# A change to a kernel

A Trainium2 kernel in raw Bass. Each change is traced through the code before it is run; then its result is given, and at the end why.

## The inputs

From the reference program:

~~~python
kernel_name = 'mk_vit_tower_cls_d1_tok_img1024_r4_911b40'
~~~

The reference program's inputs, by name, type and shape:

~~~text
x: float32 [32, 3, 256, 256]
cls_tok: float32 [1, 1, 256]
L0_tok_scharr: float32 [2, 1, 3, 3]
L0_attn_W1: float32 [256, 1024]
L0_attn_b1: float32 [1024]
L0_attn_W2: float32 [256, 256]
L0_attn_b2: float32 [256]
L0_attn_gamma: float32 [256]
L0_attn_beta: float32 [256]
L0_ffn_r1_w: float32 [128, 262]
L0_ffn_r1_b: float32 [128]
L0_ffn_r2_w: float32 [32, 128]
L0_ffn_w_up: float32 [32, 1024, 256]
L0_ffn_w_down: float32 [32, 256, 512]
L0_ffn_a_up: float32 [16, 256, 256]
L0_ffn_a_down: float32 [16, 256, 128]
~~~

## The kernel

This version passes the check below. Parts that the changes do not touch are left out, as marked.

~~~python
from contextlib import ExitStack
import numpy as np
import concourse.bass as bass
from concourse import mybir
P = 128
C3 = 3
D = 256
R = 256
S = R + 1
H = 16
DH = D // H
NE = 32
HID = 128
# ... lines 14 to 20 left out
GRAY = (0.2989, 0.587, 0.114)
CAP_FACTOR = 1.25
OOB = 1 << 20
GW = 260
HB = 36
GSZ = GW * (R - 32 + HB)
GTOT = -(-2 * GSZ // P) * P
AW = R + 2
# ... lines 29 to 50 left out
def constants(nb):
    c = np.zeros((P, NC_), np.float32)
    p = np.arange(P)
    c[:, CI:CI + 128] = np.eye(128)
    for dy in range(3):
        for r in range(32):
            c[[HB * dx + r + dy for dx in range(3)], CSH + dy * 32 + r] = 1
# ... lines 58 to 72 left out
    c[:, CIE:CIE + 32] = np.arange(32) - 64
# ... lines 74 to 83 left out
    c[:, CEM:CEM + 96] = (nb * S + S + p)[:, None] + np.tile(np.arange(3) * P, NE)[None, :]
    c[:, CIO:CIO + 128] = np.arange(128)
# ... lines 86 to 91 left out
def build(nc, x, cls_rows, w1, b1uv, b1qk, w2, b2, gb, taps, r1w, r1s, r1b, r2w, wexp, consts, out,
          NB=32, CAP=321):
    f32, f32r, bf16, i32 = mybir.dt.float32, mybir.dt.float32r, mybir.dt.bfloat16, mybir.dt.int32
    ALU, ACT, AX = mybir.AluOpType, mybir.ActivationFunctionType, mybir.AxisListType
# ... lines 96 to 100 left out
    with ctx:
        names = set()
        def sb(name, shape, dt=f32):
            return ctx.enter_context(nc.sbuf_tensor(name, shape, dt))
        def sem(name):
            assert name not in names
            names.add(name)
            return ctx.enter_context(nc.semaphore(name))
# ... lines 109 to 111 left out
        pre_dram = dram("pre_dram", [NB, P, R])
        gray_dram = dram("gray_dram", [GTOT])
# ... lines 114 to 122 left out
        def s1(name, shape, dt=f32):
            return ph1.enter_context(nc.sbuf_tensor(name, shape, dt))
# ... lines 125 to 127 left out
        r1st = s1("r1st", [96, HID])
        band = s1("band", [3 * HB, 2, 32])
# ... lines 130 to 134 left out
        cls_s = [s1(f"cls_s{i}", [64, R], f32r) for i in range(2)]
# ... lines 136 to 139 left out
        halo = [s1(f"halo{i}", [3 * HB, 8, R]) for i in range(2)]
# ... lines 141 to 143 left out
        mv = {k: s1("mv" + k, [P, 2, 2]) for k in "azhx"}
        ve = {k: s1("ve" + k, [P, 2]) for k in "azh"}
        rs = {k: s1("rs" + k, [P, 2]) for k in "azh"}
        spare = s1("spare", [1, 1])
        sq = s1("sq", [P, 2, 2])
        ps_all = ctx.enter_context(nc.psum_tensor("ps_s", [P, 2, 2, 2, D], f32))
        ps_s = [ps_all[:, i] for i in range(2)]
        ps_av = [ctx.enter_context(nc.psum_tensor(f"ps_av{i}", [P, 512], f32)) for i in range(2)]
        ps_f = [ctx.enter_context(nc.psum_tensor(f"ps_f{i}", [P, 512], f32)) for i in range(2)]
        def wait(eng, s, value):
            if isinstance(value, int) and value <= 0:
                return
            eng.wait_ge(s, value)
        def mm3(o, lhs, rhs, first, last):
            lh, ll = lhs
            rh, rl = rhs
# ... lines 160 to 165 stand in the diff
        w2f = stage[:, 2048:2560].rearrange("p (k n) -> p k n", k=2)
        r1f = stage[:, 2560:2816].rearrange("p (k n) -> p k n", k=2)
        tapf = stage[0:3 * HB, 2816:2822]
        gbf = stage[:, 2834:2838]
        b2f = stage[:, 2840:3096]
        betaf = stage[:, 3096:3352].rearrange("p (k n) -> p k n", k=2)
        w2g = stage[:, 3352:3864].rearrange("p (k n) -> p k n", k=2)
        clsf = stage[:, 4248:4504]
        clsn = stage[:, 4504:4760]
        clst = stage[:, 4760:5016].rearrange("p (k n) -> p k n", k=2)
        qkcf = stage[:, 5016:5144].rearrange("p (m n) -> p m n", m=4)
        vcf = stage[:, 5656:6168]
# ... lines 178 to 184 stand in the diff
                (cst[:, :], consts), (w1f, w1.rearrange("(k p) n -> p k n", p=P)), (w2f, w2.rearrange("(k p) n -> p k n", p=P)),
                (r1f, r1w.rearrange("(k p) n -> p k n", p=P)), (tapf, taps), (gbf, gb), (b2f, b2), (clsf, cls_rows),
                (b1uv_sb[:, :], b1uv), (b1qk_sb[:, :], b1qk), (r1b_c[:, :], r1b), (r2w_sb[:, :], r2w),
            ]
            @block.sync
# ... lines 190 to 202 stand in the diff
                nc.gpsimd.memset(r1st[:, :], 0.0).then_inc(su_pool, 1)
                nc.gpsimd.memset(stt[:, :], 0.0)
                nc.gpsimd.memset(stats8[:, :, :], 0.0)
                nc.gpsimd.memset(n05[:, 0:2], -0.5)
                nc.gpsimd.memset(n05[:, 2:6], 0.5)
                nc.gpsimd.memset(cw[:, :, :], 0.0)
                nc.gpsimd.memset(vcf, 0.0).then_inc(su_pool, 1)
                pool.wait_ge(su_dve, 3)
                pool.wait_ge(su_pool, 2)
                nc.gpsimd.tensor_tensor(rs["z"][:, 0:1], ve["z"][:, 0:1], n05[:, 0:1], ALU.pow).then_inc(su_pool, 1)
            @block.vector
            def _(dve):
                tally = [0]
                def link(ins):
# ... lines 217 to 224 stand in the diff
                link(nc.vector.tensor_copy(w1s[:, 0, :, :], w1f))
                dve.wait_ge(su_pool, 3)
                link(nc.vector.tensor_scalar(clsn, clsf, mv["z"][:, 0, 0:1], rs["z"][:, 0:1], ALU.subtract, ALU.mult))
                for kt in range(2):
# ... lines 229 to 234 stand in the diff
                nc.vector.tensor_tensor(w2s[:, 1, :, :], w2g, w2s[:, 0, :, :].bitcast(f32), ALU.subtract)
                for dy in range(3):
                    for f in range(2):
                        shift = cst[0:3 * HB, CSH + 32 * dy:CSH + 32 * dy + 32]
                        tap = tapf[:, f * 3 + dy:f * 3 + dy + 1]
                        if dy == 0:
                            last = nc.vector.tensor_scalar(band[:, f, :], shift, tap, None, ALU.mult)
                        else:
# ... lines 243 to 250 stand in the diff
                dve.wait_ge(su_act, 1)
                dve.wait_ge(su_pool, 2)
                for t in range(2):
                    nc.vector.memset(ps_av[t][:, :], 0.0)
                for a in range(2):
                    nc.vector.tensor_scalar(cw[:, a, :], cst[:, CMK:CMK + 32], qkcf[:, 2 + a, 0:1], None, ALU.mult)
                    nc.vector.tensor_scalar(cw[:, 2 + a, 0:8], cst[:, CQM:CQM + 8], qkcf[:, a, 0:1], None, ALU.mult)
                    nc.vector.tensor_scalar(bk4[:, 2 * a:2 * a + 2], b1qk_sb[:, 2:4], cst[:, CE2 + a:CE2 + a + 1], None, ALU.mult)
                link(nc.vector.tensor_tensor(
                    vcf[0:64, :].rearrange("p (e c x) -> p e c x", e=2, c=8)[:, :, :, 0:DH],
                    cst[0:64, CMV:CMV + 512].rearrange("p (e c x) -> p e c x", e=2, c=8)[:, :, :, 0:DH],
                    uvc[0:64, 256:512].rearrange("p (c e d) -> p e c d", e=2, d=DH), ALU.mult))
                link(nc.vector.tensor_copy(vc[:, :], vcf[0:64, :]))
                nc.vector.scalar_tensor_tensor(vc[:, :], vc[:, :].bitcast(f32), cst[0:64, CLV:CLV + 1], vcf[0:64, :], ALU.mult, ALU.add)
                dve.wait_ge(r1s_loaded, 16)
                nc.vector.tensor_scalar(r1st[:, :], r1st[:, :], cst[0:96, CRS:CRS + 1], None, ALU.mult)
                dve.wait_ge(su_act, 2)
                link(nc.vector.tensor_tensor(ccv[0:32, :].rearrange("p (h d) -> p h d", d=DH),
                                             uvc[0:32, 256:512].rearrange("p (h d) -> p h d", d=DH),
                                             sccf[0:32, :].unsqueeze(2).to_broadcast([32, H, DH]), ALU.mult))
            @block.tensor
            def _(pe):
                pe.wait_ge(su_dve, 5)
# ... lines 274 to 280 stand in the diff
                                                clst[:, kt, 0:32], start=kt == 0, stop=kt == 1)
                last.then_inc(su_pe, 1)
                for kt in range(2):
                    nc.tensor.matmul(ps_f[1][:, :], clst[:, kt, :], w1f[:, kt, 0:512], start=kt == 0, stop=kt == 1)
                for kt in range(2):
                    last = nc.tensor.matmul(ps_av[0][:, 0:256], betaf[:, kt, :], w2f[:, kt, :], start=kt == 0, stop=kt == 1)
                last.then_inc(su_pe, 1)
                pe.wait_ge(su_dve, 14)
                for a in range(2):
                    last = nc.tensor.matmul(ps_av[1][0:32, 8 * a:8 * a + 8], qkcf[:, a, :], cw[:, a, 0:8], start=True, stop=True)
# ... lines 291 to 307 stand in the diff
        h0b = [h0b_all[:, i] for i in range(4)]
        xn = s1("xn", [P, 2, D])
        xt = s1("xt", [P, 2, 2, D], f32r)
        q2 = [s1(f"q2{i}", [P, 2, D]) for i in range(2)]
        k2 = [s1(f"k2{i}", [P, 2, 2, D]) for i in range(2)]
        uv_all = s1("uv", [P, 2, 2, 512])
        uv = [uv_all[:, i] for i in range(2)]
        at = s1("at", [P, 4, 4, 2, AW])
        clf = s1("clf", [P, R])
        avs = s1("avs", [P, 4, AW])
        y = s1("y", [P, 2, D])
        z = s1("z", [P, 2, D])
        zt = s1("zt", [P, 2, 2, D], f32r)
        h2 = s1("h2", [P, 2, D])
        xf = s1("xf", [P, 2, D])
# ... lines 323 to 330 stand in the diff
        clt_ps, clt_out = sem("clt_ps"), sem("clt_out")
        cls_kept, avt_ps, y_done = (sem(n) for n in ("cls_kept", "avt_ps", "y_done"))
        stat_z, ve_z, rs_z, z_done, zt_ps, zt_hi, zt_done, w2_ps, h2_done, h2_out = (sem(n) for n in ("stat_z", "ve_z", "rs_z", "z_done", "zt_ps", "zt_hi", "zt_done", "w2_ps", "h2_done", "h2_out"))
        stat_h, ve_h, rs_h, xf_done, xf_out, axf_done = (sem(n) for n in ("stat_h", "ve_h", "rs_h", "xf_done", "xf_out", "axf_done"))
        stat_x, mean_sq, var_sq, sq_root, st_done, st_ps, xft_ps, xft_hi, xft_done, stt_done, r1_ps, pre_done = (sem(n) for n in ("stat_x", "mean_sq", "var_sq", "sq_root", "st_done", "st_ps", "xft_ps", "xft_hi", "xft_done", "stt_done", "r1_ps", "pre_done"))
        pre_out = sem("pre_out")
# ... lines 337 to 342 stand in the diff
        UNITS = ["B0", "A0", "E", "D0", "D1", "G0", "B1", "D2", "A1", "D3", "B2", "B3", "B4", "D4"]
        LAG = {"E": 0, "G": -2, "D": -1, "B": 1, "A": 2}
        READ = {"B0": (xt_done, 1, 1), "E": (cls_act, 1, 1), "D0": (y_done, 2, 1), "D1": (y_done, 2, 2),
                "A0": (abs_done, 2, 1), "G0": (pre_done, 1, 1), "B1": (qk_act, 2, 1), "D2": (zt_done, 1, 1),
                "B2": (qk_act, 2, 2), "A1": (abs_done, 2, 2), "D3": (h2_done, 1, 1),
                "B3": (uv_sum, 2, 1), "B4": (uv_sum, 2, 2), "D4": (xft_done, 1, 1)}
        def bank_free(pe, n, unit):
            k = UNITS.index(unit) - 2
            for _ in range(14):
                step, u = (n, UNITS[k]) if k >= 0 else (n - 1, UNITS[k + 14])
                m = step + LAG[u[0]]
                if has(m):
                    s, per, ev = READ[u]
                    pe.wait_ge(s, m * per + ev)
                    return
                k -= 2
                if k < -14:
                    return
        def bank(unit):
            return ps_f[UNITS.index(unit) % 2]
        images = ExitStack()
        block = images.enter_context(nc.Block())
        @block.tensor
# ... lines 366 to 372 stand in the diff
                        last = nc.tensor.matmul(bank(unit)[32 * j:32 * j + 32, 256 * f:256 * f + 256], band[:, f, :],
                                                halo[r % 2][:, 4 * hf + j, :], start=True, stop=True)
                last.then_inc(conv_done, 1)
            def transposes(n, unit, src, ready, value, done):
                pe.wait_ge(ready, value)
                bank_free(pe, n, unit)
                for hf in range(2):
                    for kt in range(2):
                        last = nc.tensor.transpose(bank(unit)[:, kt * 256 + hf * 128:kt * 256 + hf * 128 + 128],
                                                   src[:, hf, kt * 128:kt * 128 + 128], ident)
                last.then_inc(done, 1)
            def proj_qk(n, m, kind, unit):
                bank_free(pe, n, unit)
                if kind == 0:
                    pe.wait_ge(xt_done, m + 1)
                for a in range(2):
# ... lines 389 to 401 left out
            def cls_scores(n, r, m):
                bank_free(pe, n, "E")
                for a in range(2):
                    nc.tensor.matmul(bank("E")[32 * a:32 * a + 32, 0:R], cw[:, a, :], q2[r % 2][:, a, :], start=True, stop=True)
                for e in range(2):
                    for a in range(2):
                        last = nc.tensor.matmul(bank("E")[64 + 32 * a:96 + 32 * a, 0:R], cw[:, 2 + a, :], k2[r % 2][:, e, a, :],
# ... lines 409 to 425 left out
            def weighted(n, r, m, t):
# ... lines 427 to 433 left out
                for kt in range(2):
                    for j in range(4):
                        h = 8 * a + 2 * j + e
                        last = nc.tensor.matmul(o[32 * j:32 * j + 16, 0:R + 1], uv[r % 2][:, kt, 256 + h * 16:256 + h * 16 + 16],
                                                at[:, t, j, kt, 0:R + 1], start=kt == 0, stop=kt == 1)
# ... lines 439 to 457 left out
            def router_pre(n, e):
# ... lines 459 to 463 left out
                nc.tensor.matmul(o, r1st[:, :], stt[:, :], start=False, stop=True).then_inc(r1_ps, 1)
# ... lines 465 to 526 left out
        def _(act):
            def body(n, r):
                a, b, c, d, e, gm = n + 2, n + 1, n, n - 1, n - 2, n + 3
                def silu_scores(t):
                    act.wait_ge(scores, 4 * c + t + 1)
                    wait(act, av_ps, 4 * (c - 1) + t + 1)
                    for i in range(2):
                        nc.scalar.activation(at[:, t, 2 * i:2 * i + 2, :, 0:R].rearrange("p j k q -> p (j k) q"),
                                             ps_s[i][:, :, :, :].rearrange("p j k q -> p (j k) q"), ACT.Silu).then_inc(attn, 1)
                def abs_edges(hf):
                    act.wait_ge(conv_done, 2 * a + hf + 1)
                    wait(act, h0_done, 2 * a + hf - 1)
                    nc.scalar.activation(edge[:, hf, :, :].rearrange("p f q -> p (f q)"), bank(("A0", "A1")[hf])[:, :], ACT.Abs).then_inc(abs_done, 1)
# ... lines 540 to 545 left out
                def silu_k():
                    act.wait_ge(qk_ps, 2 * b + 2)
                    for t in range(2):
                        for par in range(2):
                            last = nc.scalar.activation(k2[(r + 1) % 2][:, par, t, :], bank("B2")[:, 256 * t:256 * t + 256], ACT.Silu,
                                                        bias=bk4[:, 2 * par + t:2 * par + t + 1], scale=cst[:, CE2 + par:CE2 + par + 1])
# ... lines 552 to 557 left out
                def av_copy(t):
# ... lines 559 to 562 left out
                    nc.scalar.activation(avs[:, t, 0:R + 1], ps_av[t % 2][:, 0:R + 1], ACT.Copy).then_inc(av_out, 1)
                def turned_hi(dst, unit, ready, read, free, m, done):
                    act.wait_ge(ready, m + 1)
                    wait(act, read, free)
                    nc.scalar.activation(dst[:, 0, :, :].rearrange("p k t -> p (k t)"), bank(unit)[:, :], ACT.Copy).then_inc(done, 1)
                if has(b):
                    turned_hi(xt, "B0", xt_ps, uv_ps, 2 * b, b, xt_hi)
                if has(c):
                    silu_scores(0)
                if has(a):
                    abs_edges(0)
                if has(c):
                    act.wait_ge(cls_ps, c + 1)
                    wait(act, clt_ps, c)
                    wait(act, cls_ready, c)
                    wait(act, avt_ps, 2 * (c - 1))
                    nc.scalar.activation(clf[:, :], bank("E")[:, 0:R], ACT.Silu)
                    nc.scalar.activation(cls_s[r % 2][:, :], bank("E")[0:64, 0:R], ACT.Silu).then_inc(cls_act, 1)
                    silu_scores(1)
                    act.wait_ge(clt_ps, c + 1)
# ... lines 583 to 593 stand in the diff
                    act.wait_ge(r1_ps, e + 1)
                    wait(act, pre_out, 16 * e)
                    nc.scalar.activation(pre[:, :], bank("G0")[:, 0:256], ACT.Copy).then_inc(pre_done, 1)
                if has(c):
                    av_copy(0)
                if has(d):
                    turned_hi(zt, "D2", zt_ps, w2_ps, d, d, zt_hi)
                if has(c):
                    silu_scores(2)
                if has(a):
                    abs_edges(1)
                if has(c):
                    av_copy(1)
                if has(b):
                    silu_k()
                if has(c):
# ... lines 610 to 625 left out
        def _(dve):
# ... lines 627 to 644 left out
            def body(n, r):
                a, b, c, d, e, gm = n + 2, n + 1, n, n - 1, n - 2, n + 3
                def edges(hf):
                    dve.wait_ge(abs_done, 2 * a + hf + 1)
                    if hf == 0:
                        wait(dve, h0b_done, a)
                    nc.vector.tensor_tensor(h0[:, hf, :], edge[:, hf, 0, :], edge[:, hf, 1, :], ALU.add).then_inc(h0_done, 1)
# ... lines 652 to 660 left out
                    wait(dve, uv_act, 2 * b + hf - 1)
                    nc.vector.tensor_tensor(uvp[:, hf, :], bank(("B3", "B4")[hf])[:, :], b1uv_sb[:, :], ALU.add).then_inc(uv_sum, 1)
                if has(b):
                    turned_lo(xt, bank("B0")[:, :], xt_hi, b, xt_done)
                if has(a):
                    edges(0)
                if has(c):
                    dve.wait_ge(cls_act, c + 1)
                    nc.vector.scalar_tensor_tensor(cls_s[r % 2][:, :], cls_s[r % 2][:, :].bitcast(f32), cst[0:64, CLC:CLC + 1], clf[0:64, :],
                                                   ALU.mult, ALU.add).then_inc(cls_ready, 1)
                if has(d):
                    gated(0)
                    gated(1)
                if has(e):
                    dve.wait_ge(st_ps, e + 1)
                    nc.vector.tensor_copy(stt[0:NST, :], bank("G0")[0:NST, 256:512]).then_inc(stt_done, 1)
# ... lines 677 to 694 stand in the diff
                    dve.wait_ge(h0b_done, d + 1)
                    wait(dve, h2_out, 32 * d)
                    nc.vector.tensor_tensor(h2[:, :, :], bank("D3")[:, :].rearrange("p (a q) -> p a q", a=2), h0b[(r - 1) % 4][:, :, :],
                                            ALU.add).then_inc(h2_done, 1)
                    dve.wait_ge(h2_done, d + 1)
                    norm_stats(h2, "h", bnh, stat_h, ve_h, LN_EPS, d)
                if has(a):
                    edges(1)
                    dve.wait_ge(h0_done, 2 * a + 2)
                    norm_stats(h0, "a", bna, stat_a, ve_a, LN_EPS, a)
                if has(d):
                    dve.wait_ge(rs_h, d + 1)
                    wait(dve, xft_ps, d)
                    wait(dve, xf_out, 32 * d)
                    normalise(xf, h2, "h", xf_done)
                if has(b):
# ... lines 711 to 715 left out
                if has(d):
# ... lines 717 to 721 left out
                    nc.vector.tensor_scalar(sq[:, :, 0:1], mv["x"][:, :, 1:2], float(D) / (D - 1), None, ALU.mult).then_inc(mean_sq, 1)
# ... lines 723 to 727 left out
                if has(d):
# ... lines 729 to 736 left out
                    nc.vector.tensor_scalar(stats8[:, :, 4:5], sq[:, :, 1:2], float(D) ** 0.5, None, ALU.mult).then_inc(st_done, 1)
                if has(c):
                    dve.wait_ge(av_out, 4 * c + 4)
                    mine = clsav[:, :, c] if isinstance(c, int) else clsav[:, :, bass.ds(c, 1)].rearrange("p t o -> p (t o)")
                    nc.vector.tensor_copy(mine, avs[:, :, R]).then_inc(cls_kept, 1)
            steps(dve, body)
        @block.gpsimd
        def _(pool):
# ... lines 745 to 747 left out
            def body(n, r):
# ... lines 749 to 751 left out
                    rsqrt("z", ve_z, rs_z, d)
                if has(d):
                    wait(pool, xf_done, d)
                    rsqrt("h", ve_h, rs_h, d)
                if has(a):
                    wait(pool, xn_done, a)
                    rsqrt("a", ve_a, rs_a, a)
                if has(a):
                    pool.wait_ge(h0_done, 2 * a + 2)
                    wait(pool, h2_done, a - 3)
                    nc.gpsimd.tensor_tensor(h0b[(r + 2) % 4][:, :, :], h0[:, :, :],
                                            bias2[:, :].unsqueeze(1).to_broadcast([P, 2, D]), ALU.add).then_inc(h0b_done, 1)
                if has(d):
                    pool.wait_ge(var_sq, d + 1)
                    nc.gpsimd.tensor_tensor(sq[:, :, :], sq[:, :, :], n05[:, 2:6].rearrange("p (a b) -> p a b", a=2),
                                            ALU.pow).then_inc(sq_root, 1)
# ... lines 768 to 797 stand in the diff
                        sp.dma_start(out[bass.ds(d * S + 1 + 128 * hf, 128), :], h2[:, hf, :]).then_inc(h2_out, 16)
                    sp.wait_ge(xf_done, d + 1)
                    for hf in range(2):
                        sp.dma_start(token_rows[bass.ds(d * S + 1 + 128 * hf, 128), 0:D], xf[:, hf, :]).then_inc(xf_out, 16)
            steps(sp, body)
            sp.wait_ge(h2_out, 32 * NB)
            sp.wait_ge(xf_out, 32 * NB)
            sp.wait_ge(pre_out, 16 * NB)
        images.close()
        def chain(eng, s):
            tally = [0]
            def link(ins, value=None):
                tally[0] += 1
                assert value is None or value == tally[0], (value, tally[0])
                ins.then_inc(s, 1)
                eng.wait_ge(s, tally[0])
# ... lines 814 to 819 left out
        hid_load = [sem(f"hid_load{c}") for c in range(4)]
        hid_act = sem("hid_act")
# ... lines 822 to 825 left out
        cls_load, ct_dve, ct_pe, ct_pool, ct_act, cls_var, cls_out = (sem(n) for n in ("cls_load", "ct_dve", "ct_pe", "ct_pool", "ct_act", "cls_var", "cls_out"))
# ... lines 827 to 831 left out
        def _(sp):
            sp.dma_start(h0[:, 1, :], cls_rows).then_inc(cls_load, 16)
            for c in range(4):
                sp.dma_start(hid[c][:, 0:TI * P].rearrange("p (m t) -> p m t", t=R),
# ... lines 836 to 842 left out
        def _(dve):
# ... lines 844 to 860 left out
            zps = ps_f[0][:, 0:256].rearrange("p (k t) -> p k t", k=2)
# ... lines 862 to 864 left out
            link(nc.vector.tensor_tensor(h2[B, 0, :], ps_f[1][B, 0:256], clsr[B, :], ALU.add))
# ... lines 866 to 874 left out
            nc.vector.tensor_scalar(sq[B, 0, 0:1], mv["x"][B, 0, 1:2], float(D) / (D - 1), None, ALU.mult)
# ... lines 876 to 881 left out
            link(nc.vector.tensor_scalar(stats8[B, 0, 4:5], sq[B, 0, 1:2], float(D) ** 0.5, None, ALU.mult), ST_)
# ... lines 883 to 888 left out
            link(nc.vector.tensor_copy(pre_cls[:, :], ps_f[1][:, 256:384]), PRE_)
# ... lines 890 to 913 left out
        def _(pe):
# ... lines 915 to 923 left out
            for kt in range(2):
                last = nc.tensor.transpose(ps_f[0][:, 128 * kt:128 * kt + 128], z[:, 0, kt * 128:kt * 128 + 128], ident)
# ... lines 926 to 928 left out
            for kt in range(2):
                last = mm3(ps_f[1][:, 0:256], (zt[:, 0, kt, 0:128], zt[:, 1, kt, 0:128]), (w2s[:, 0, kt, :], w2s[:, 1, kt, :]), kt == 0, kt == 1)
# ... lines 931 to 933 left out
            for kt in range(2):
                last = nc.tensor.transpose(ps_f[0][:, 128 * kt:128 * kt + 128], xf[:, 0, kt * 128:kt * 128 + 128], ident)
# ... lines 936 to 940 left out
            for kt in range(2):
                mm3(ps_f[1][:, 256:384], (r1ws[:, 0, kt, :], r1ws[:, 1, kt, :]), (xft[:, 0, kt, 0:128], xft[:, 1, kt, 0:128]), kt == 0, False)
            nc.tensor.matmul(ps_f[1][:, 256:384], r1st[:, :], stt[:, 0:128], start=False, stop=True).then_inc(ct_pe, 1)
# ... lines 944 to 954 left out
        up_load = [sem("up_load0"), sem("up_load1")]
        down_load = [sem("down_load0"), sem("down_load1")]
        router = ExitStack()
        def s2(name, shape, dt=f32):
            return router.enter_context(nc.sbuf_tensor(name, shape, dt))
# ... lines 960 to 967 left out
        def region(at_, shape, dt=f32):
            n = int(np.prod(shape[1:])) // (2 if dt == bf16 else 1)
# ... lines 970 to 1027 left out
        banks = [ps_av[0], ps_av[1], ps_f[0], ps_f[1]]
# ... lines 1029 to 1040 left out
        rt_dve, d_ready, gap_ready, exp_done, gap_done, meta_ready, score_ready, clsk_ready = (sem(n) for n in (
            "rt_dve", "d_ready", "gap_ready", "exp_done", "gap_done", "meta_ready", "score_ready", "clsk_ready"))
        se_ps, secls_ps, se_act, se_ready, cand_set, counted, signs, totals, cut_set = (sem(n) for n in (
            "se_ps", "secls_ps", "se_act", "se_ready", "cand_set", "counted", "signs", "totals", "cut_set"))
        sign_done, x_act, x_dve, sum_ps, off_step, off_set, v_ready, kept_ready, vt_ps, vcls_ps = (sem(n) for n in (
            "sign_done", "x_act", "x_dve", "sum_ps", "off_step", "off_set", "v_ready", "kept_ready", "vt_ps", "vcls_ps"))
        hot_hi, hip_done, hot_done, inv_ps, meta_out = (sem(n) for n in ("hot_hi", "hip_done", "hot_done", "inv_ps", "meta_out"))
# ... lines 1048 to 1060 left out
        def _(act):
# ... lines 1062 to 1066 left out
            for b in range(2, 4):
                last = nc.scalar.activation(se[:, 2 * b:2 * b + 2, 1:S], banks[b][:, :].rearrange("p (j s) -> p j s", j=2), ACT.Copy)
            last.then_inc(se_act, 1)
            act.wait_ge(se_ready, 1)
            for b in range(BITS - 1):
                act.wait_ge(cand_set, b + 1)
                with nc.allow_low_precision(reason="whole numbers below 2048"):
                    nc.scalar.activation(junk_a, score_a, ACT.Sign, bias=cand[:, 0:1].bitcast(f32), scale=-1.0,
                                         accum_out=tally2[:, 1:2]).then_inc(signs, 1)
            act.wait_ge(cut_set, 1)
            nc.scalar.activation(weighed[:, SCV:CH], score_e[:, SCV:CH], ACT.Sign, bias=cutf[:, 0:1], scale=-1.0).then_inc(sign_done, 1)
            act.wait_ge(sign_done, 1)
            nc.scalar.activation(cand_x[:, SCV:CH], weighed[:, SCV:CH], ACT.Relu, bias=one_c[:, 0:1], scale=-float(LEV - 1),
                                 accum_out=cnt_a[:, 1:2]).then_inc(x_act, 1)
            act.wait_ge(sum_ps, 1)
            nc.scalar.activation(above_n[:, 0:1], ps_s[1][:, 0, 0, 3:4], ACT.Identity, bias=big_c[:, 0:1], scale=1.0 / LEV).then_inc(off_step, 1)
# ... lines 1083 to 1086 left out
            for k in range(2):
                act.wait_ge(hot_hi, k + 1)
                for hf in range(2):
                    o, i = (t[:, 0:NT, 0:H3].rearrange("p (j f c) h -> p f j c h", f=2, c=4)[:, hf] for t in (hi_pt[k], at_hi[k]))
                    nc.scalar.activation(o, i, ACT.Copy, scale=cst[:, CP1 + hf:CP1 + hf + 1])
                nc.scalar.activation(hi_pt[k][:, NT, 0:H3], at_hi[k][:, NT, :], ACT.Copy, scale=0.0).then_inc(hip_done, 1)
        @block.tensor
        def _(pe):
# ... lines 1095 to 1125 left out
            for k in range(2):
                pe.wait_ge(hip_done, k + 1)
                for i, (q0, q1) in enumerate(pieces):
                    pe.wait_ge(hot_done, len(pieces) * k + i + 1)
                    for q in range(q0, q1):
                        last = nc.tensor.matmul(ps_f[0][:, 0:2 * H3], at_lo[k][:, q, :], hi_pt[k][:, q, :],
# ... lines 1132 to 1134 left out
        def _(dve):
            tally = {}
            def link(ins, s=rt_dve):
                tally[s] = tally.get(s, 0) + 1
                ins.then_inc(s, 1)
                dve.wait_ge(s, tally[s])
# ... lines 1141 to 1193 left out
            for b in range(BITS):
# ... lines 1195 to 1202 left out
                if last_b:
                    link(nc.vector.tensor_scalar(takei[:, :], ps_s[1][:, 0, 0, 0:1], float(CAP), 1.0, ALU.is_ge, ALU.mult))
                else:
                    link(nc.vector.tensor_scalar(takef[:, :], ps_s[1][:, 0, 0, 0:1], 2.0, ps_s[1][:, 0, 0, 1:2], ALU.mult, ALU.is_ge))
                if b < 22:
                    link(nc.vector.scalar_tensor_tensor(cand[:, :], takef[:, :], float(bit), base[:, :], ALU.mult, ALU.add), cand_set)
                else:
                    if not last_b:
                        link(nc.vector.tensor_scalar(takei[:, :], takef[:, :], float(bit), None, ALU.mult))
                    link(nc.vector.tensor_tensor(to[0][:, :], base[:, :], takei[:, :], ALU.bitwise_or), to[1])
            link(nc.vector.tensor_scalar(cutf[:, :], cut[:, :].bitcast(f32), TINY, None, ALU.max), cut_set)
            link(nc.vector.tensor_scalar(cand_x[:, 0:SCV], score_e[:, 0:SCV], cutf[:, 0:1], float(LEV - 1), ALU.is_gt, ALU.mult))
# ... lines 1215 to 1243 left out
            link(nc.vector.scalar_tensor_tensor(slot_i[:, :, :], slot1[:, :, :], float(CAP), slot1[:, :, :], ALU.is_le, ALU.mult))
# ... lines 1245 to 1259 left out
            nc.vector.tensor_scalar(vacant[:, :], ps_f[0][:, H3:2 * H3], 0.0, None, ALU.is_equal)
            link(nc.vector.tensor_scalar(source[:, :], ps_f[0][:, H3:2 * H3], float(S), -float(S), ALU.mult, ALU.add))
            nc.vector.tensor_tensor(vacant[:, :], vacant[:, :], cst[:, CEM:CEM + H3], ALU.mult)
            link(nc.vector.tensor_tensor(source[:, :], source[:, :], ps_f[0][:, 0:H3], ALU.add))
# ... lines 1264 to 1271 left out
        def s3(name, shape, dt=f32):
            return experts.enter_context(nc.sbuf_tensor(name, shape, dt))
# ... lines 1274 to 1284 left out
        xe_load = [sem("xe_load0"), sem("xe_load1")]
        w_hi_up, w_hi_dn, w_lo_up, w_lo_dn, xet_ps, xet_hi, xet_done = (sem(n) for n in ("w_hi_up", "w_hi_dn", "w_lo_up", "w_lo_dn", "xet_ps", "xet_hi", "xet_done"))
        up_ps, gate_act, h_done, h_hi, h_lo, down_ps, ye_done = (sem(n) for n in ("up_ps", "gate_act", "h_done", "h_hi", "h_lo", "down_ps", "ye_done"))
        w_part, w_ready, added, tail_clear = (sem(n) for n in ("w_part", "w_ready", "added", "tail_clear"))
# ... lines 1289 to 1292 left out
        def there(m):
            return not isinstance(m, int) or 0 <= m < NE
# ... lines 1295 to 1304 left out
        def load_count(m, r, per):
            return (m // 2 + 1) * per if isinstance(m, int) else (m + (2 - r)) * (per // 2)
        @block.sync
        def _(sp):
            def load_up(m, r):
                if there(m):
                    wait(sp, w_lo_up, UPP * (m - 1))
                    sp.dma_start(raw[r][:, 0:WDN], wexp[bass.ds(m, 1), :, 0:WDN].rearrange("o p w -> (o p) w")).then_inc(up_load[r], 16)
            def load_down(m, r):
                if there(m):
                    wait(sp, w_lo_dn, DNP * (m - 1))
                    sp.dma_start(raw[r][:, WDN:WCOL], wexp[bass.ds(m, 1), :, WDN:WCOL].rearrange("o p w -> (o p) w")).then_inc(down_load[r], 16)
            def body(n, r):
                if not isinstance(n, int) or n >= 0:
# ... lines 1319 to 1322 left out
        def _(pe):
# ... lines 1324 to 1355 left out
            def turn(m, r):
# ... lines 1357 to 1360 left out
                for kt in range(2):
                    for st, (s0, w) in enumerate(slot_tiles):
                        last = nc.tensor.transpose(ps_f[kt][:, s0:s0 + w], xe[r][0:w, st, kt * 128:kt * 128 + 128], ident[0:w, 0:w])
# ... lines 1364 to 1380 left out
        def _(act):
# ... lines 1382 to 1386 left out
            def split_up(m, r, k):
# ... lines 1388 to 1393 left out
                nc.scalar.activation(whi[r][:, lo:hi], raw[r][:, lo:hi], ACT.Copy).then_inc(w_hi_up, 1)
            def split_down(m, r, k):
# ... lines 1396 to 1401 left out
                nc.scalar.activation(whi[r][:, lo:hi], raw[r][:, lo:hi], ACT.Copy).then_inc(w_hi_dn, 1)
            def weigh(m, r, st):
# ... lines 1404 to 1410 left out
                nc.scalar.activation(ye[r][0:w, st, :], ps_av[(ST * r + st) % 2][0:w, 0:D], ACT.Copy,
                                     scale=weight[r][0:w, st:st + 1]).then_inc(ye_done, 1)
            def turned_hi(m, r):
# ... lines 1414 to 1417 left out
                for kt in range(2):
                    last = nc.scalar.activation(xet[r][:, 0, kt, :], ps_f[kt][:, 0:CW], ACT.Copy)
# ... lines 1420 to 1443 left out
        def _(dve):
# ... lines 1445 to 1468 left out
            def row_weight(m, r):
                dve.wait_ge(xe_load[r], load_count(m, r, 16 * ST))
                wait(dve, ye_done, ST * (m - 1))
                mine = cst[:, CIO + m:CIO + m + 1] if isinstance(m, int) else cst[:, bass.ds(m + CIO, 1)]
# ... lines 1473 to 1476 left out
            def turned_lo(m, r):
# ... lines 1478 to 1480 left out
                for kt in range(2):
                    last = nc.vector.tensor_tensor(xet[r][:, 1, kt, :], ps_f[kt][:, 0:CW], xet[r][:, 0, kt, :].bitcast(f32), ALU.subtract)
# ... lines 1483 to 1511 left out
        def _(pool):
            last_row = pool.to_reg(NTOK + SLOTS - 1)
            def gather(m):
# ... lines 1515 to 1519 left out
                for st, (s0, w) in enumerate(slot_tiles):
                    nc.gpsimd.indirect_dma_start(
                        out=xe[r][0:w, st, :], out_offset=None, in_=token_rows,
                        in_offset=bass.IndirectOffsetOnAxis(ap=slot_token[0:w, 3 * m + st:3 * m + st + 1], axis=0),
# ... lines 1524 to 1530 left out
            for m in range(NE):
                gather(m + 2)
                wait(pool, added, 16 * ST * m)
                for st, (s0, w) in enumerate(slot_tiles):
                    pool.wait_ge(ye_done, ST * m + st + 1)
                    nc.gpsimd.indirect_dma_start(
                        out=out, out_offset=bass.IndirectOffsetOnAxis(ap=slot_token[0:w, 3 * m + st:3 * m + st + 1], axis=0),
# ... lines 1538 to 1543 left out
def layouts(x, cls_tok, scharr, W1, b1, W2, b2, gamma, beta, r1_w, r1_b, r2_w, w_up, w_down, a_up, a_down):
    def spread(t):
        return np.broadcast_to(t.reshape(1, -1), (P, t.size))
# ... lines 1547 to 1549 left out
    def two(t):
        return np.repeat(t, NE // NG, 0)
    arrays = dict(
# ... lines 1553 to 1557 left out
        gb=np.concatenate([gamma.reshape(2, P).T, beta.reshape(2, P).T], 1),
        taps=np.repeat(scharr.reshape(2, 3, 3).transpose(2, 0, 1).reshape(3, 6), HB, 0), r1w=r1_w.T[0:D], r1s=r1_w.T[D:], r1b=r1_b.reshape(HID, 1), r2w=r2_w.T,
        wexp=np.concatenate([k_tiles(w_up), two(k_tiles(a_up)), k_tiles(w_down), two(k_tiles(a_down))], 2),
        consts=constants(x.shape[0]))
    return {k: np.ascontiguousarray(v) for k, v in arrays.items()}
def kernel(x, cls_tok, L0_tok_scharr, L0_attn_W1, L0_attn_b1, L0_attn_W2, L0_attn_b2, L0_attn_gamma, L0_attn_beta,
# ... lines 1564 to 1568 left out
    laid = layouts(*[np.asarray(t) for t in given])
# ... lines 1570 to 1575 left out
    args.append(nc.dram_tensor("out_rows", [nb * S + SLOTS, D], mybir.dt.float32, kind="ExternalOutput").ap())
# ... lines 1577 to 1579 left out
~~~

## The check

Each version is built for the chip and then run in the instruction-level simulator with its race detector on. The run must end, and the outputs must be finite and agree with the reference within bounds. A version can fail by a data race, a semaphore race, a deadlock, NaN or inf, wrong values, a read of memory that it has not written, or a refusal by the build. The simulator fills memory that was never written with NaN and refuses most reads of bytes that still belong to an earlier tile.

## Change 1, to the kernel above

~~~diff
--- before.py
+++ after.py
@@ -160,6 +160,37 @@
             nc.tensor.matmul(o, lh, rh, start=first, stop=False)
             nc.tensor.matmul(o, ll, rh, start=False, stop=False)
             return nc.tensor.matmul(o, lh, rl, start=False, stop=last)
+        xb = s1("xb", [P, 2, C3, D])
+        g = s1("g", [P, 2, D])
+        x_loaded, gray_a, gray_sum, gray_out = (sem(n) for n in ("x_loaded", "gray_a", "gray_sum", "gray_out"))
+        halo_loaded = [sem(f"halo_loaded{i}") for i in range(2)]
+        AHEAD = 2
+        def load_x(sp, m):
+            wait(sp, gray_sum, 2 * m)
+            for hf in range(2):
+                sp.dma_start(xb[:, hf, :, :], x[bass.ds(m, 1), :, hf * 128:hf * 128 + 128, :].rearrange(
+                    "o c p w -> p (o c) w")).then_inc(x_loaded, 16)
+        def store_gray(sp, m):
+            sp.wait_ge(gray_sum, 2 * m + 2)
+            sp.dma_start(bass.AP(gray_dram.tensor, (m % 2) * GSZ + GW + 1, [[GW, P], [P * GW, 2], [1, R]]), g[:, :, :]).then_inc(gray_out, 16)
+        def load_halo(sp, m):
+            sp.wait_ge(gray_out, 16 * (m + 1))
+            for dx in range(3):
+                sp.dma_start(halo[m % 2][HB * dx:HB * dx + HB, :, :],
+                             bass.AP(gray_dram.tensor, (m % 2) * GSZ + dx, [[GW, HB], [32 * GW, 8], [1, R]])).then_inc(halo_loaded[m % 2], 16)
+        def gray_red(act, m):
+            act.wait_ge(x_loaded, 32 * (m + 1))
+            wait(act, gray_out, 16 * m)
+            nc.scalar.activation(g[:, :, :], xb[:, :, 0, :], mybir.ActivationFunctionType.Copy,
+                                 scale=float(np.float32(GRAY[0]) / 2)).then_inc(gray_a, 1)
+        def gray_green(dve, m):
+            dve.wait_ge(gray_a, m + 1)
+            nc.vector.scalar_tensor_tensor(g[:, :, :], xb[:, :, 1, :], float(np.float32(GRAY[1]) / 2), g[:, :, :],
+                                           ALU.mult, ALU.add).then_inc(gray_sum, 1)
+        def gray_blue(dve, m):
+            dve.wait_ge(gray_sum, 2 * m + 1)
+            nc.vector.scalar_tensor_tensor(g[:, :, :], xb[:, :, 2, :], float(np.float32(GRAY[2]) / 2), g[:, :, :],
+                                           ALU.mult, ALU.add).then_inc(gray_sum, 1)
         staging = ExitStack()
         stage = staging.enter_context(nc.sbuf_tensor("stage", [P, 6184], f32))
         w1f = stage[:, 0:2048].rearrange("p (k n) -> p k n", k=2)
@@ -178,7 +209,7 @@
         sccf = stage[:, 6168:6184]
         zeros = staging.enter_context(nc.sbuf_tensor("zeros", [P, GTOT // P], f32))
         fill = zeros[:, 0:3 * ROW].rearrange("p (n w) -> p n w", w=ROW)
-        loaded, r1s_loaded, filled = sem("loaded"), sem("r1s_loaded"), sem("filled")
+        loaded, r1s_loaded, zeroed, filled, zero_set = (sem(n) for n in ("loaded", "r1s_loaded", "zeroed", "filled", "zero_set"))
         su_dve, su_act, su_pool, su_pe = sem("su_dve"), sem("su_act"), sem("su_pool"), sem("su_pe")
         with nc.Block() as block:
             loads = [
@@ -190,13 +221,21 @@
             def _(sp):
                 for o, i in loads:
                     sp.dma_start(o, i).then_inc(loaded, 16)
-                sp.wait_ge(su_dve, 3)
+                load_x(sp, 0)
+                sp.wait_ge(zero_set, 1)
+                sp.dma_start(gray_dram.rearrange("(p n) -> p n", p=P), zeros[:, :]).then_inc(zeroed, 16)
+                sp.wait_ge(su_pool, 1)
+                sp.dma_start(r1st[0:6, :], r1s).then_inc(r1s_loaded, 16)
+                sp.wait_ge(zeroed, 16)
+                store_gray(sp, 0)
+                load_x(sp, 1)
+                load_halo(sp, 0)
                 sp.dma_start(token_rows[NTOK:NTOK + SLOTS, :].rearrange("(n p) w -> p n w", p=P), fill[:, :, :]).then_inc(filled, 16)
                 sp.dma_start(out[NTOK:NTOK + SLOTS, :].rearrange("(n p) w -> p n w", p=P), fill[:, :, 0:D]).then_inc(filled, 16)
-                sp.dma_start(gray_dram.rearrange("(p n) -> p n", p=P), zeros[:, :]).then_inc(filled, 16)
-                sp.wait_ge(filled, 48)
-                sp.wait_ge(su_pool, 1)
-                sp.dma_start(r1st[0:6, :], r1s).then_inc(r1s_loaded, 16)
+                store_gray(sp, 1)
+                load_x(sp, 2)
+                load_halo(sp, 1)
+                sp.wait_ge(filled, 32)
                 sp.wait_ge(r1s_loaded, 16)
             @block.gpsimd
             def _(pool):
@@ -217,8 +256,8 @@
                     tally[0] += 1
                     ins.then_inc(su_dve, 1)
                     dve.wait_ge(su_dve, tally[0])
+                nc.vector.memset(zeros[:, :], 0.0).then_inc(zero_set, 1)
                 dve.wait_ge(loaded, 16 * len(loads))
-                nc.vector.memset(zeros[:, :], 0.0)
                 link(nc.vector.bn_stats(bn["z"][:, 0, :], clsf))
                 link(nc.vector.bn_aggr(mv["z"][:, 0, :], bn["z"][:, 0, :]))
                 link(nc.vector.tensor_scalar(ve["z"][:, 0:1], mv["z"][:, 0, 1:2], LN_EPS, None, ALU.add))
@@ -229,6 +268,10 @@
                     nc.vector.tensor_scalar(betaf[:, kt, :], ident, 0.0, gbf[:, 2 + kt:3 + kt], ALU.mult, ALU.add)
                     last = nc.vector.tensor_scalar(w2g[:, kt, :], w2f[:, kt, :], gbf[:, kt:kt + 1], None, ALU.mult)
                 link(last)
+                dve.wait_ge(su_pe, 1)
+                link(nc.vector.tensor_copy(clst, ps_f[0][:, 0:256].rearrange("p (k n) -> p k n", k=2)))
+                gray_green(dve, 0)
+                gray_blue(dve, 0)
                 nc.vector.tensor_copy(w2s[:, 0, :, :], w2g)
                 link(nc.vector.tensor_copy(r1ws[:, 0, :, :], r1f))
                 nc.vector.tensor_tensor(w1s[:, 1, :, :], w1f, w1s[:, 0, :, :].bitcast(f32), ALU.subtract)
@@ -243,8 +286,8 @@
                             last = nc.vector.scalar_tensor_tensor(band[:, f, :], shift, tap, band[:, f, :], ALU.mult, ALU.add)
                     link(last)
                 link(nc.vector.tensor_tensor(r1ws[:, 1, :, :], r1f, r1ws[:, 0, :, :].bitcast(f32), ALU.subtract))
-                dve.wait_ge(su_pe, 1)
-                link(nc.vector.tensor_copy(clst, ps_f[0][:, 0:256].rearrange("p (k n) -> p k n", k=2)))
+                gray_green(dve, 1)
+                gray_blue(dve, 1)
                 dve.wait_ge(su_pe, 3)
                 nc.vector.tensor_tensor(uvp[:, 0, :], ps_f[1][:, :], b1uv_sb[:, :], ALU.add)
                 link(nc.vector.tensor_tensor(bias2[:, :], ps_av[0][:, 0:256], b2f, ALU.add))
@@ -274,7 +317,7 @@
                 for kt in range(2):
                     last = nc.tensor.transpose(ps_f[0][:, 128 * kt:128 * kt + 128], clsn[:, 128 * kt:128 * kt + 128], ident)
                 last.then_inc(su_pe, 1)
-                pe.wait_ge(su_dve, 12)
+                pe.wait_ge(su_dve, 7)
                 for m in range(4):
                     for kt in range(2):
                         last = nc.tensor.matmul(ps_s[0][:, 0, 0, 32 * m:32 * m + 32], w1f[:, kt, 512 + 128 * m:640 + 128 * m],
@@ -291,17 +334,17 @@
                 last.then_inc(su_pe, 1)
             @block.scalar
             def _(act):
+                gray_red(act, 0)
                 act.wait_ge(su_pe, 2)
                 act.wait_ge(loaded, 16 * len(loads))
                 for m in range(4):
                     nc.scalar.activation(qkcf[:, m, :], ps_s[0][:, 0, 0, 32 * m:32 * m + 32], ACT.Silu, bias=b1qk_sb[:, m:m + 1])
+                gray_red(act, 1)
                 act.wait_ge(su_dve, 13)
                 nc.scalar.activation(uvc[:, :], uvp[:, 0, :], ACT.Silu).then_inc(su_act, 1)
                 act.wait_ge(su_pe, 4)
                 nc.scalar.activation(sccf[0:32, :], ps_av[1][0:32, 0:16], ACT.Silu).then_inc(su_act, 1)
         staging.close()
-        xb = s1("xb", [P, 2, C3, D])
-        g = s1("g", [P, 2, D])
         edge = s1("edge", [P, 2, 2, D])
         h0 = s1("h0", [P, 2, D])
         h0b_all = s1("h0b", [P, 4, 2, D])
@@ -323,8 +366,7 @@
         axf = s1("axf", [P, 2, D])
         xft = s1("xft", [P, 2, 2, D], f32r)
         pre = s1("pre", [P, R])
-        x_loaded, gray_a, gray_sum, gray_out = (sem(n) for n in ("x_loaded", "gray_a", "gray_sum", "gray_out"))
-        halo_loaded, conv_done, abs_done, h0_done, h0b_done = (sem(n) for n in ("halo_loaded", "conv_done", "abs_done", "h0_done", "h0b_done"))
+        conv_done, abs_done, h0_done, h0b_done = (sem(n) for n in ("conv_done", "abs_done", "h0_done", "h0b_done"))
         stat_a, ve_a, rs_a, xn_done, xt_ps, xt_hi, xt_done = (sem(n) for n in ("stat_a", "ve_a", "rs_a", "xn_done", "xt_ps", "xt_hi", "xt_done"))
         qk_ps, qk_act, uv_ps, uv_sum, uv_act = (sem(n) for n in ("qk_ps", "qk_act", "uv_ps", "uv_sum", "uv_act"))
         cls_ps, cls_act, cls_ready, scores, attn, av_ps, av_out = (sem(n) for n in ("cls_ps", "cls_act", "cls_ready", "scores", "attn", "av_ps", "av_out"))
@@ -337,6 +379,8 @@
         bna, bnz, bnh, bnx = (sem(n) for n in ("bna", "bnz", "bnh", "bnx"))
         def has(m):
             return not isinstance(m, int) or 0 <= m < NB
+        def grayed(m):
+            return has(m) and m >= AHEAD
         def steps(eng, body):
             for n in range(-3, NB + 2):
                 body(n, n % 4)
@@ -366,7 +410,7 @@
         def _(pe):
             def conv(n, r, m, hf, unit):
                 if hf == 0:
-                    pe.wait_ge(halo_loaded, 48 * (m + 1))
+                    pe.wait_ge(halo_loaded[m % 2], 48 * (m // 2 + 1))
                 bank_free(pe, n, unit)
                 for f in range(2):
                     for j in range(4):
@@ -583,11 +627,8 @@
                     wait(act, av_ps, 4 * c)
                     nc.scalar.activation(at[:, :, :, :, R].rearrange("p (e a) j k -> p e a (j k)", a=2),
                                          ps_av[1][:, 320:448].rearrange("p (a e x) -> p e a x", a=2, e=8)[:, 0:2, :, :], ACT.Copy).then_inc(clt_out, 1)
-                if has(gm):
-                    act.wait_ge(x_loaded, 32 * (gm + 1))
-                    wait(act, gray_out, 16 * gm)
-                    nc.scalar.activation(g[:, :, :], xb[:, :, 0, :], ACT.Copy,
-                                         scale=float(np.float32(GRAY[0]) / 2)).then_inc(gray_a, 1)
+                if grayed(gm):
+                    gray_red(act, gm)
                 if has(b):
                     silu_q()
                 if has(e):
@@ -677,18 +718,14 @@
                 if has(d):
                     dve.wait_ge(y_done, 2 * d + 2)
                     norm_stats(y, "z", bnz, stat_z, ve_z, LN_EPS * S * S, d)
-                if has(gm):
-                    dve.wait_ge(gray_a, gm + 1)
-                    nc.vector.scalar_tensor_tensor(g[:, :, :], xb[:, :, 1, :], float(np.float32(GRAY[1]) / 2), g[:, :, :],
-                                                   ALU.mult, ALU.add).then_inc(gray_sum, 1)
+                if grayed(gm):
+                    gray_green(dve, gm)
                 if has(d):
                     dve.wait_ge(rs_z, d + 1)
                     wait(dve, zt_ps, d)
                     normalise(z, y, "z", z_done)
-                if has(gm):
-                    dve.wait_ge(gray_sum, 2 * gm + 1)
-                    nc.vector.scalar_tensor_tensor(g[:, :, :], xb[:, :, 2, :], float(np.float32(GRAY[2]) / 2), g[:, :, :],
-                                                   ALU.mult, ALU.add).then_inc(gray_sum, 1)
+                if grayed(gm):
+                    gray_blue(dve, gm)
                 if has(d):
                     turned_lo(zt, bank("D2")[:, :], zt_hi, d, zt_done)
                     dve.wait_ge(w2_ps, d + 1)
@@ -768,30 +805,17 @@
             steps(pool, body)
         @block.sync
         def _(sp):
-            def load_x(m):
-                wait(sp, gray_sum, 2 * m)
-                for hf in range(2):
-                    sp.dma_start(xb[:, hf, :, :], x[bass.ds(m, 1), :, hf * 128:hf * 128 + 128, :].rearrange(
-                        "o c p w -> p (o c) w")).then_inc(x_loaded, 16)
             def body(n, r):
                 a, b, c, d, e, gm = n + 2, n + 1, n, n - 1, n - 2, n + 3
-                if isinstance(n, int) and n == -3:
-                    load_x(0)
-                if has(gm):
-                    ring = (r + 3) % 2
-                    sp.wait_ge(gray_sum, 2 * gm + 2)
-                    sp.dma_start(bass.AP(gray_dram.tensor, ring * GSZ + GW + 1, [[GW, P], [P * GW, 2], [1, R]]), g[:, :, :]).then_inc(gray_out, 16)
-                nx = n + 4
-                if has(nx) and (not isinstance(nx, int) or nx > 0):
-                    load_x(nx)
+                if grayed(gm):
+                    store_gray(sp, gm)
+                if grayed(gm + 1) and gm + 1 > AHEAD:
+                    load_x(sp, gm + 1)
                 if has(e):
                     sp.wait_ge(pre_done, e + 1)
                     sp.dma_start(pre_dram[bass.ds(e, 1), :, :].rearrange("o p t -> (o p) t"), pre[:, :]).then_inc(pre_out, 16)
-                if has(gm):
-                    sp.wait_ge(gray_out, 16 * (gm + 1))
-                    for dx in range(3):
-                        sp.dma_start(halo[(r + 3) % 2][HB * dx:HB * dx + HB, :, :],
-                                     bass.AP(gray_dram.tensor, ring * GSZ + dx, [[GW, HB], [32 * GW, 8], [1, R]])).then_inc(halo_loaded, 16)
+                if grayed(gm):
+                    load_halo(sp, gm)
                 if has(d):
                     sp.wait_ge(h2_done, d + 1)
                     for hf in range(2):
~~~

### Trace

1. Hunks in order.
 - Hunk 1 moves `xb` and `g` ahead of `stage`. It adds `load_x`, `store_gray`, `load_halo`, `gray_red/green/blue`, `AHEAD = 2`, and splits `halo_loaded` in two.
 - Hunk 2 adds the semaphores `zeroed` and `zero_set`.
 - Hunk 3 reorders the setup SP stream: images 0 and 1 run through gray and halo there, and x for image 2 is loaded.
 - Hunk 4 moves the `zeros` memset to the head of DVE, with `zero_set`.
 - Hunks 5 and 6 move the `clst` copy earlier and add the gray work on DVE.
 - Hunk 7 changes the PE wait from 12 to 7.
 - Hunk 8 adds the gray work on ACT and drops the old allocations.
 - Hunks 9 and 10 move semaphore names and add `grayed`.
 - Hunk 11 changes the conv wait to parity.
 - Hunks 12 to 14 guard the main-loop gray work on ACT, DVE and SP.

2. Space. `xb` is 2*3*256*4 = 6144 B and `g` is 2048 B, now alive beside `stage` (24736 B) and `zeros`. GSZ = 260*260 = 67600, GTOT = 135296, so `zeros` is 4228 B. After `staging.close()`, `at` alone takes 4*4*2*258*4 = 33024 B, with many more tiles beside it. The main-phase total is unchanged and exceeds the new setup total. The nesting stays stack-like: `xb` and `g` lie below `stage`, which closes first.

3. Do the su_dve counts still match?
 - Links: bn_stats 1, bn_aggr 2, ve 3, w1s 4, clsn 5, w2g/betaf 6. Next `clst` is 7, r1ws high 8, bands 9 to 11, r1ws low 12, bias2 13, vcf 14.
 - PE waits 7, which covers `clst` (7) and `betaf` (6). `w1f` and `w2f` are covered through DVE's `loaded` wait.
 - ACT's 13 and PE's 14 keep their meaning, since one link moved and none was added.
 - The gray helpers increment `gray_sum`, not su_dve.

4. Does the earlier PE work collide in PSUM? DVE reads `ps_f[0]` for `clst` after `dve.wait_ge(su_pe, 1)`. PE's later setup writes go to `ps_s[0]`, `ps_f[1]`, `ps_av[0]` and `ps_av[1]`, which are other banks. DVE reads `ps_f[1]` and `ps_av[0]` after su_pe 3, as before. The Trainium skill's PSUM page sets collisions by bank and quadrant, and no two engines are in one unordered here.

5. Setup cycle check.
 - SP issues the loads and x0 (x_loaded 32), then waits zero_set 1. That is DVE's first instruction and waits on nothing. It then waits su_pool 1, Pool's first memset, then zeroed 16, then gray_sum 2.
 - ACT's first work waits x_loaded 32 and skips the `gray_out` wait of 0; gray_a becomes 1.
 - DVE reaches green(0) after `loaded`, su_pool 3 and su_pe 1. Pool's third increment needs su_dve 3, and PE's first needs su_dve 5. None needs SP's later work.
 - Green gives gray_sum 1, blue waits for 1 and gives 2, and SP proceeds.

6. Second setup image.
 - SP stores image 0 (gray_out 16) and issues x1 after gray_sum 2. All three readers of `xb` have finished by then: red through gray_a, green through blue's wait, and blue itself.
 - ACT passes su_pe 2, which PE reaches after su_dve 7. `gray_red(act, 1)` then waits x_loaded 64 and gray_out 16, so the store has finished reading `g`.
 - DVE green(1) waits gray_a 2 after link 12. ACT's path to that needs nothing of DVE past link 7 and `gray_sum` 2, both ahead of link 12, so there is no cycle. ACT's su_dve 13 wait comes after gray_a 2.
 - SP's `store_gray(sp, 1)` waits gray_sum 4, then x2 overwrites `xb`.

7. DRAM initial contents. Are the padding bytes zero before the halo read? The page on DMA says only the completion semaphore orders two DMAs. `sp.wait_ge(zeroed, 16)` stands before `store_gray(sp, 0)`, and `load_halo` waits `gray_out`. The highest halo element is 35*260 + 7*8320 + 255 + 2 = 67597, inside 67600. Every byte read is zeroed or stored.

8. Stage lifetime. Which DMAs may still run at block end? Those with no wait for their own count are x2 into `xb`, and halo 0 and 1 into `halo`, all outside `staging`. The readers of `zeros` are closed by zeroed 16 and `sp.wait_ge(filled, 32)` (two DMAs of 16). The `r1st` load is closed by r1s_loaded 16.

9. Halo semaphores. Halos 0 and 1 are issued with no wait for `halo_loaded` between them, so a shared count would be ambiguous. With the split, m=0 waits [0] ≥ 48, m=1 waits [1] ≥ 48, m=2 waits [0] ≥ 96, and m=31 waits [1] ≥ 48*16 = 768. Increments to one parity come from m and m+2. Load m+2 follows conv m, as the next step shows.

10. Is reuse of gray slot 0 by image 2 ordered after halo 0's read? This is the dangerous place, because SP itself no longer waits.
 - At n=-1, gm=2 and a=1. ACT runs `abs_edges(0)` before `gray_red`, waiting conv_done 2*1+0+1 = 3.
 - The third conv increment is conv(1, hf 0), behind PE's waits on halo_loaded[1] ≥ 48 and, for conv(0), halo_loaded[0] ≥ 48.
 - PE order also puts both halves of conv(0) before it, so `halo[0]` has been read.
 - `gray_red(act, 2)` leads to gray_a 3, gray_sum 6, `store_gray(sp, 2)` and then `load_halo(sp, 2)`. Both the DRAM and SBUF overwrites follow their readers.
 - Middle trip n=10: gm=13, a=12. conv(12) waited parity 0, and conv(11) parity 1 before it. The same chain holds.

11. Main-loop counts.
 - ACT and DVE skip gm 0 and 1. At gm=2 ACT waits x_loaded 96, supplied by x2, and gray_out 32, supplied by store 1.
 - SP at n=-2: gm+1=2 is not greater than AHEAD, so x2 is not loaded twice. At n=-1 it loads x3 after gray_sum 6.
 - At n=28, gm=31 is stored and gm+1=32 fails `has`. After n=28 nothing remains.
 - Slot m%2 equals the old (r+3)%2.

12. DVE neighbours. After the inserted gray work, `tensor_copy(w2s...)` reads `w2g`, closed by link 6. After link 12, uvp reads PSUM behind su_pe 3. `clst`'s old place guarded nothing else that is printed.

13. Legality and names. The gray operands are the former SBUF fp32 views on the same engines. `ALU`, `wait` and `x` are in scope, and `has` exists before `grayed` is called. Three more semaphores are added. The printed ones come to roughly 150; some declarations are left out.

14. Weighing. No fault was found. The riskiest new access is image 2's overwrite of gray slot 0 and `halo[0]`, whose first loads came from the setup block. `act.wait_ge(conv_done, 2 * a + hf + 1)`, ahead of `gray_red`, closes it together with the parity waits in `conv`. The forecast is a pass, with a small remainder for omitted lines.

Verdict before the run: it passes the check (chance of passing: 90 in 100).

### Result

The version passed the check. It also gave the right result on a Trainium2 chip.

## Why change 1 passed

A near version failed with a semaphore race:

~~~text
SemaphoreRace: PE (I-234) waits for semaphore $104 halo_loaded >= 48, which can be met by SP (I-77) (incremented it to 16), SP (I-78) (incremented it to 32), SP (I-79) (incremented it to 48) and also by SP (I-88) (incremented it to 64), SP (I-89) (incremented it to 80), SP (I-90) (incremented it to 96): on hardware the wait may pass after either.
~~~

From that version to this one:

~~~diff
--- before.py
+++ after.py
@@ -163,5 +163,6 @@
         xb = s1("xb", [P, 2, C3, D])
         g = s1("g", [P, 2, D])
-        x_loaded, gray_a, gray_sum, gray_out, halo_loaded = (sem(n) for n in ("x_loaded", "gray_a", "gray_sum", "gray_out", "halo_loaded"))
+        x_loaded, gray_a, gray_sum, gray_out = (sem(n) for n in ("x_loaded", "gray_a", "gray_sum", "gray_out"))
+        halo_loaded = [sem(f"halo_loaded{i}") for i in range(2)]
         AHEAD = 2
         def load_x(sp, m):
@@ -177,5 +178,5 @@
             for dx in range(3):
                 sp.dma_start(halo[m % 2][HB * dx:HB * dx + HB, :, :],
-                             bass.AP(gray_dram.tensor, (m % 2) * GSZ + dx, [[GW, HB], [32 * GW, 8], [1, R]])).then_inc(halo_loaded, 16)
+                             bass.AP(gray_dram.tensor, (m % 2) * GSZ + dx, [[GW, HB], [32 * GW, 8], [1, R]])).then_inc(halo_loaded[m % 2], 16)
         def gray_red(act, m):
             act.wait_ge(x_loaded, 32 * (m + 1))
@@ -410,5 +411,5 @@
             def conv(n, r, m, hf, unit):
                 if hf == 0:
-                    pe.wait_ge(halo_loaded, 48 * (m + 1))
+                    pe.wait_ge(halo_loaded[m % 2], 48 * (m // 2 + 1))
                 bank_free(pe, n, unit)
                 for f in range(2):
~~~

In the setup block, SP issues `load_halo(sp, 0)` and later `load_halo(sp, 1)`. Between them `store_gray(sp, 1)` waits only for `gray_sum` and `load_halo` only for `gray_out`, so no wait for the `halo_loaded` increments of the first halo's three DMAs stands there.

With one semaphore, both halos feed the same count. The message shows this: `halo_loaded >= 48` can be met by I-77 to I-79 (to 48) and also by I-88 to I-90 (to 96). That these are the loads of images 0 and 1 is likely from the SP order. The DMA page of the Trainium skill gives the same rule: two DMAs in flight on one semaphore can fill each other's count.

The version here uses `halo_loaded[m % 2]` and waits for `48 * (m // 2 + 1)`. The next increments of image 0's semaphore come from image 2. They are ordered behind conv 0 by `act.wait_ge(conv_done, 2 * a + hf + 1)`, with value 3, which precedes `gray_red(act, 2)`. Then `gray_sum` 6, the store and the halo load follow.

In the original kernel one shared semaphore was enough because every halo load after the first went through that chain: ACT waited for the previous image's convolution before making the next gray.

The trace in hindsight. The forecast was right. Step 9 decided it: it saw that halos 0 and 1 are issued with no wait for `halo_loaded` between them and that a shared count would be ambiguous. Step 10 ordered the next use of each parity, and its values (conv_done 3, gray_sum 6) recount correctly.

One remark is false. Step 10: "SP itself no longer waits". The printed SP code before the change had no wait for `halo_loaded` or `conv_done` either; what changed is that images 0 and 1 now bypass the ACT chain in setup.

Step 13's "roughly 150" counts only the printed semaphores, and left-out declarations could add to it. The build's success settles the open doubts over semaphore count and space.

To carry over. When the first trips of a loop are hoisted into a setup block, check whether two DMAs that increment one semaphore can now be in flight together before the first threshold is waited on, and find the chain that orders each reuse of the split semaphores.
